# A change to a kernel

A Trainium2 kernel in raw Bass. Each change is traced through the code before it is run; then its result is given, and at the end why.

## The inputs

From the reference program:

~~~python
kernel_name = 'mk_lm_tower_d2_tok_ids256_r4_dab3f9'
~~~

The reference program's inputs, by name, type and shape:

~~~text
x: int32 [4, 1024]
L0_tok_W: float32 [64, 4360]
L0_ffn_ln1_w: float32 [64]
L0_ffn_ln2_w: float32 [64]
L0_ffn_wq: float32 [64, 64]
L0_ffn_wk: float32 [32, 64]
L0_ffn_wv: float32 [32, 64]
L0_ffn_wo: float32 [64, 64]
L0_ffn_router_w: float32 [8, 64]
L0_ffn_w1: float32 [8, 170, 64]
L0_ffn_w2: float32 [8, 64, 170]
L0_ffn_w3: float32 [8, 170, 64]
L1_attn_Wq: float32 [64, 64]
L1_attn_bq: float32 [64]
L1_attn_Wk: float32 [64, 64]
L1_attn_bk: float32 [64]
L1_attn_Wv: float32 [64, 64]
L1_attn_bv: float32 [64]
L1_ffn_router_w: float32 [32, 64]
L1_ffn_router_b: float32 [32]
L1_ffn_W1: float32 [32, 64, 16]
L1_ffn_b1: float32 [32, 16]
L1_ffn_W2: float32 [32, 16, 64]
L1_ffn_b2: float32 [32, 64]
~~~

## The kernel

This version passes the check below. Parts that the changes do not touch are left out, as marked.

~~~python
from contextlib import ExitStack
import concourse.bass as bass
import numpy as np
from concourse import mybir
F32 = mybir.dt.float32
F32R = mybir.dt.float32r
BF16 = mybir.dt.bfloat16
I32 = mybir.dt.int32
U32 = mybir.dt.uint32
ALU = mybir.AluOpType
ACT = mybir.ActivationFunctionType
AX = mybir.AxisListType
P = 128
B, L, D = 4, 1024, 64
VOCAB = 4360
T = L // P
HALF = 512
C = L // HALF
TH = T // C
NH, NKV, HD = 4, 2, 16
NE, TOPK, HID = 8, 2, int(8 / 3 * D)
EH = NE * HID
MT = -(-EH // P)
E1, H1 = 32, 16
M1 = E1 * H1 // P
LN_EPS, RMS_EPS = 1e-5, 1e-6
NEG = -1e30
COLS = {}
_at = 0
for _name, _n in (("qk", 96), ("qk_swapped", 96), ("v", 32), ("router", NE), ("w1", EH), ("w3", EH),
                  ("q2", P), ("k2", P), ("v2", D), ("router2", E1), ("w1_2", E1 * H1)):
    COLS[_name] = (_at, _at + _n)
    _at += _n
WCOLS = _at
GROUP1 = (0, COLS["v"][1])
GROUP2 = (COLS["router"][0], COLS["w3"][1])
GROUP3 = (COLS["q2"][0], WCOLS)
def causal_tiles(width_of):
    out = []
    for blk in range(T):
        for c in range(C):
            w = width_of(blk, c)
            if w > 0:
                n = min(NH, HALF // w)
                n = {1: 1, 2: 2, 3: 2, 4: 4}[n]
                out += [(blk, c, w, tuple(range(h, h + n))) for h in range(0, NH, n)]
    return out
MAX_TILES = causal_tiles(lambda blk, c: min(HALF, P * (blk + 1) - HALF * c))
PROB_TILES = causal_tiles(lambda blk, c: min(HALF, HALF * (c + 1) - P * blk))
NMAX, NPROB = len(MAX_TILES), len(PROB_TILES)
NSELF = T * C
NRING = 8
NHID = 8
FILLS = 7
DVE_EMBED, DVE_FRONT = 3, 16
DVE_ROUTE, DVE_BACK = 13, 23
def steps_of(tiles):
    out, step, inside = [], -1, 0
    for u, tile in enumerate(tiles):
        inside = inside + 1 if u and tiles[u - 1][:2] == tile[:2] else 0
        step += inside % 2 == 0
        out.append(step)
    return out
MAX_STEP, PROB_STEP = steps_of(MAX_TILES), steps_of(PROB_TILES)
def parts(name, n):
    return ["%s.%d" % (name, k) for k in range(n)]
EMBED = ["emb", "rstd1", "x1", "x1T", "x1H", "x1L"] + parts("attn1", T + 1)
ATTEND = ["c1", "h1", "rstd2", "x2", "rrms2", "x2d", "x2T", "x2H", "x2L", "qk.0", "qk.1", "qk.2", "qkh", "qkl", "v"] \
    + parts("max", MAX_STEP[-1] + 1) + ["negm"] + parts("prob", PROB_STEP[-1] + 2) \
    + ["heads", "y", "yT", "wo", "x3", "rrms3", "x3d"]
ROUTE = ["x3T", "x3H", "x3L", "router", "lmax", "top2", "weights", "rwT", "rwL"]
EXPERTS = parts("moe", MT * C + 1) + ["moe_out", "h2", "rstd4", "x4", "x4T", "x4H", "x4L", "q2", "q2L", "v2", "k2", "k2L"] \
    + parts("max3", T) + ["negm3"] + parts("attn3", T + 1) \
    + ["c3", "h3", "rstd5", "x5", "x5T", "x5H", "x5L", "lg5", "top1", "othersT", "chosen"]
FINISH = parts("ffn5", M1 + 1) + ["out", "h4", "store"]
def alternate(a, b):
    both = [((k + 0.5) / len(x), n, step) for n, x in enumerate((a, b)) for k, step in enumerate(x)]
    return [step for _, _, step in sorted(both)]
def beside(a, b, *ends):
    out, i, j = [], 0, 0
    for end_a, end_b in (*ends, (a[-1], b[-1])):
        i1, j1 = a.index(end_a) + 1, b.index(end_b) + 1
        out += alternate(a[i:i1], b[j:j1])
        i, j = i1, j1
    return out
ATTEND_BESIDE_EXPERTS = beside(
    ATTEND, EXPERTS,
    ("v", "moe.17"), ("max.19", "k2L"), ("negm", "max3.3"), ("prob.8", "negm3"), ("prob.20", "attn3.8"))
EMBED_BESIDE_FINISH = beside(EMBED, FINISH + ROUTE)
EMBED_BESIDE_ROUTE = beside(EMBED, ROUTE)
def take_steps(order, *stages):
    coming = [next(stage, None) for stage in stages]
    for name in order:
        for n, stage in enumerate(stages):
            while coming[n] == name:
                coming[n] = next(stage, None)
    assert coming == [None] * len(stages), coming
def pipeline(eng, embed, attend, route, experts, finish):
    take_steps(EMBED, embed(0))
    take_steps(ATTEND, attend(0))
    take_steps(EMBED_BESIDE_ROUTE, embed(1), route(0))
    with eng.Fori(1, B - 1, 1) as i:
        take_steps(ATTEND_BESIDE_EXPERTS, attend(i), experts((i, -1)))
        take_steps(EMBED_BESIDE_FINISH, embed((i, 1)), finish((i, -1)), route(i))
    take_steps(ATTEND_BESIDE_EXPERTS, attend(B - 1), experts(B - 2))
    take_steps(FINISH + ROUTE, finish(B - 2), route(B - 1))
    take_steps(EXPERTS, experts(B - 1))
    take_steps(FINISH, finish(B - 1))
def first(i):
    return isinstance(i, int) and i == 0
def at(eng, i, per, n):
    if isinstance(i, int):
        return i * per + n
    if isinstance(i, tuple):
        i, ahead = i
        n += ahead * per
    if n == 0:
        eng.reg_alu(WAIT_REGISTER[eng.engine], i * per, 1, ALU.max)
    else:
        eng.reg_alu(WAIT_REGISTER[eng.engine], i * per, n, ALU.add)
    return WAIT_REGISTER[eng.engine]
WAIT_REGISTER = {}
def tower(nc, a, out):
    ctx = ExitStack()
    with ctx:
        def sb(name, shape, dt=F32):
            return ctx.enter_context(nc.sbuf_tensor(name, shape, dt))
        def ps(name, shape, dt=F32):
            return ctx.enter_context(nc.psum_tensor(name, shape, dt))
# ... lines 130 to 151 left out
        negm_dram = nc.dram_tensor("negm_rows", (NH * T, P), F32, kind="Internal").ap()
        negm3_dram = nc.dram_tensor("negm3_rows", (T, P), F32, kind="Internal").ap()
        def wait_apart(eng, sem, count):
            eng.wait_ge(signal["started"], 1)
            eng.wait_ge(sem, count)
        def weight(name, lo=0, n=None):
            c0, c1 = COLS[name]
            return w_s[:, c0 + lo:(c1 if n is None else c0 + lo + n)]
# ... lines 160 to 171 left out
        prob = sb("prob", [P, NRING, HALF])
# ... lines 173 to 193 left out
        ot = sb("ot", [P, L])
# ... lines 195 to 213 left out
        ub = sb("ub", [P, 2, HALF])
        hid = sb("hid", [P, NHID, HALF])
        w_f = hid[:].rearrange("p r n -> p (r n)")[:, 0:WCOLS]
        mt = sb("mt", [P, HALF])
# ... lines 218 to 223 left out
        weights = bxd[:].rearrange("p (u t) r d -> p u (t r d)", u=2)
        qh = sb("qh", [P, L], F32R)
        ql = sb("ql", [D + 1, L], F32R)
        ka = sb("ka", [P, L], F32R)
        k2 = sb("k2", [D + 1, L], F32R)
        v2 = sb("v2", [P, T, D])
        sums = sa
        bprob = hid
        mx3 = sb("mx3", [P, C, T])
        m3 = sb("m3", [P, T])
        negm3 = sb("negm3", [T, P], F32R)
        brsum = sb("brsum", [P, TH, C])
        batt = sb("batt", [P, T, D])
        h3 = sb("h3", [P, T, D])
        lg5 = sb("lg5", [P, T, E1])
        top8b = sb("top8b", [P, T, 8])
        topib = sb("topib", [P, T, 8], U32)
        topfb = sb("topfb", [P, T])
        others = sb("others", [P, T, E1])
        otherst = sb("otherst", [E1, L], BF16)
        chosent = sa[0:E1].rearrange("p c n -> p (c n)")
        mt2 = mt
        h4 = sb("h4", [P, T, D])
        fw = ps("fw", [P, 2, HALF])
        fo = ps("fo", [P, 2, HALF])
        bw = ps("bw", [P, 2, HALF])
        bo = ps("bo", [P, 2, HALF])
        attn1_ring = (fw[:, 0, :], fw[:, 1, :], fo[:, 0, :])
        max_ring = (fw[:, 0, :], fw[:, 1, :], fo[:, 1, :])
        max3_ring = (bw[:, 0, :], bw[:, 1, :], bo[:, 1, :])
        ffn5_ring = (bw[:, 0, :], bw[:, 1, :], bo[:, 0, :])
        names = """started ident_loaded const_loaded w1_loaded w2_loaded w_scaled w_high w_split w_ready const_cast filled spread_copied v1_zeroed
            idx_loaded emb_gathered emb_used step_f step_b
            var1 rstd1 x1_ready x1T hh1 aa1 ll1 aal1 s1 e1 pv1 h1_ready
            var2 rstd2 ssq2 rrms2 x2_ready x2T hh2 ll2 qk_ps rope_used qk_ready qkh_ready qkl_ready
            v_ps v_ready spread_done sm max_used max_ready maxT negm_ready negm_stored negm_placed negm3_stored
            s2 e2 pv2 ot_ready otT y_ready yT yt_ready wo_ps x3_ready ssq3 rrms3 x3_done
            x3T hh3 ll3 lg_ps lmax_ready ex_ready rw_ready rwT wth_ready wt_ready
            moe_a moe_b moe_w silu ub_ready hid_ready w2_step moe_out mt_ready mtT h2_ready
            var4 rstd4 x4_ready x4T hh4 ll4 q_ps qh_ready ql_ready k_ps ka_ready k2_ready kal_ready
            v2_ps v2_ready sm3 max3_used m3_ready c1_ready c1T sum3_pool sum3_dve c3_ready c3T m3T negm3_ready negm3_placed
            s3 e3 pv3 h3_ready var5 rstd5 x5_ready x5T hh5 ll5 lg5_ps others_ready othersT
            otherst_ready chosent_ready s5 hid5_ready w5_step out5 mt5_ready mt5T h4_ready h4_free
            """.split()
        signal = {n: ctx.enter_context(nc.semaphore(n)) for n in names}
        def dup(ap):
            return ap.unsqueeze(2).to_broadcast([P, ap.shape[1], D])
        def by_half(x):
            return x.rearrange("p (c t) d -> p t c d", c=C)
        block = ctx.enter_context(nc.Block())
        @block.sync
        def _(sp):
            WAIT_REGISTER[sp.engine] = sp.alloc_register("wait_value")
# ... lines 277 to 280 left out
            early = [ (ident16, a["ident16"]), (mask_qk, a["mask_qk"]),
                     (mask_kq, a["mask_kq"]), (cos, a["cos"]), (sin, a["sin"]), (wo, a["wo"]), (iota, a["iota"]),
                     *((dst, a["spread"][:, c0:c1]) for c0, c1, dst in spread_f), (block16, a["block16"]), (w2_2, a["w2_2"]), (b1_2, a["b1_2"]),
                     (b2_2, a["b2_2"]), (bq, a["bq"]), (bk, a["bk"])]
            for dst, src in early:
                sp.dma_start(dst[:], src).then_inc(signal["const_loaded"], 16)
            sp.dma_start(bv[:], a["bv"].partition_broadcast(P)).then_inc(signal["const_loaded"], 16)
            sp.dma_start(rb[:], a["rb"].partition_broadcast(P)).then_inc(signal["const_loaded"], 16)
# ... lines 289 to 291 left out
            def embed(i):
                yield from ()
            def attend(i):
                yield "qkh"
                def spread_rows(dst, src):
                    sp.dma_start(dst.bitcast(F32), src.bitcast(F32)).then_inc(signal["spread_done"], 16)
                sp.wait_ge(signal["qkh_ready"], at(sp, i, C, C))
                for r in (0, 2):
# ... lines 300 to 316 left out
            def route(i):
                yield from ()
            def experts(i):
                yield "negm3"
                sp.wait_ge(signal["negm3_ready"], at(sp, i, 1, 1))
                sp.dma_start(negm3_dram, negm3[:].bitcast(F32)).then_inc(signal["negm3_stored"], 16)
                sp.wait_ge(signal["negm3_stored"], at(sp, i, 16, 16))
                sp.dma_start(ql[D:D + 1, :].bitcast(F32), negm3_dram.rearrange("(o t) n -> o (t n)", o=1)) \
                    .then_inc(signal["negm3_placed"], 16)
            def finish(i):
                yield "store"
                sp.wait_ge(signal["h4_ready"], at(sp, i, 1, 1))
                b = i[0] + i[1] if isinstance(i, tuple) else i
                sp.dma_start(out[bass.ds(b, 1)].rearrange("b (t p) d -> p (b t) d", p=P), h4[:]) \
                    .then_inc(signal["h4_free"], 16)
# ... lines 332 to 334 left out
        def _(pool):
            WAIT_REGISTER[pool.engine] = pool.alloc_register("wait_value")
            pool.memset(minus_half[:], -0.5).then_inc(signal["started"], 1)
            def load_tokens(b):
                pool.dma_start(idx[:], a["x"][bass.ds(b, 1)].rearrange("b p t -> p (b t)")) \
                    .then_inc(signal["idx_loaded"], 16)
                wait_apart(pool, signal["idx_loaded"], at(pool, b, 16, 16))
            def gather(t):
                pool.indirect_dma_start(emb[:, t, :], None, a["table"], bass.IndirectOffsetOnAxis(idx[:, t:t + 1], 0)) \
                    .then_inc(signal["emb_gathered"], 16)
            def power(i, ready, v, dst, done):
                wait_apart(pool, ready, at(pool, i, 1, 1))
                pool.tensor_tensor(dst[:], v[:], minus_half[:], ALU.pow).then_inc(done, 1)
            def embed(i):
                yield "rstd1"
                power(i, signal["var1"], veps, rstd, signal["rstd1"])
# ... lines 351 to 363 left out
            def route(i):
                yield from ()
            def experts(i):
                for u in range(MT * C):
# ... lines 368 to 370 left out
                    if u >= NHID:
                        pool.wait_ge(signal["w2_step"], at(pool, i, MT, (u - NHID) // C + 1))
                    pool.wait_ge(signal["spread_copied"], at(pool, i, MT * C, u + 1))
                    pool.tensor_tensor(hid[0:n, u % NHID, :], ub[0:n, u % 2, :], weights[0:n, u % 2, :], ALU.mult) \
# ... lines 375 to 377 left out
                for j in range(1, T):
# ... lines 379 to 381 left out
                    else:
                        pool.wait_ge(signal["sum3_pool"], at(pool, i, T - 1, j - 1))
                    pool.wait_ge(signal["e3"], at(pool, i, NSELF, C * j + 0 + 1))
                    before = bprob[:, 0, :] if j == 1 else sums[:, 0, :]
                    pool.tensor_tensor(sums[:, 0, :], before, bprob[:, (C * j + 0) % NHID, :], ALU.add) \
# ... lines 387 to 389 left out
            def finish(i):
                yield from ()
# ... lines 392 to 404 left out
        def _(act):
            WAIT_REGISTER[act.engine] = act.alloc_register("wait_value")
            def copy(dst, src):
                return act.activation(dst, src, ACT.Copy)
            def high(i, ready, psum, dst, done):
                for c in range(C):
                    act.wait_ge(ready, at(act, i, C, c + 1))
                    copy(dst[:, HALF * c:HALF * c + HALF], psum[:, c, :]).then_inc(done, 1)
            def embed(i):
                yield "x1H"
                for c in range(C):
                    half = slice(HALF * c, HALF * c + HALF)
                    act.wait_ge(signal["x1T"], at(act, i, C, c + 1))
                    copy(hh[:, half], fo[:, c, :]).then_inc(signal["hh1"], 1)
                    copy(aa[:, half], fo[:, c, :]).then_inc(signal["aa1"], 1)
                for u in range(NSELF):
                    j, c = u // C, u % C
                    yield "attn1.%d" % j
                    act.wait_ge(signal["s1"], at(act, i, NSELF, u + 1))
                    if u >= NRING:
                        act.wait_ge(signal["pv1"], at(act, i, T, (u - NRING) // C + 1))
                    act.activation(prob[:, u % NRING, :], attn1_ring[u % 3], ACT.Exp, scale=1.0 / 8,
                                   accum_out=esum1[:, j, c:c + 1]).then_inc(signal["e1"], 1)
            def attend(i):
                yield "c1"
                act.wait_ge(signal["pv1"], at(act, i, T, T))
                copy(ot[:, 0:HALF], fo[:, 1, :]).then_inc(signal["c1_ready"], 1)
                if first(i):
                    act.wait_ge(signal["const_loaded"], 16 * 17)
                    for c0, c1, src in spread_f:
                        copy(spread[:, c0:c1], src).then_inc(signal["const_cast"], 1)
                    act.wait_ge(signal["filled"], FILLS)
                yield "x2H"
                high(i, signal["x2T"], fo, hh, signal["hh2"])
                yield "qkh"
                for c in range(C):
                    act.wait_ge(signal["qk_ready"], at(act, i, C, c + 1))
                    copy(qkh[:, HALF * c:HALF * c + HALF], qk[:, HALF * c:HALF * c + HALF]).then_inc(signal["qkh_ready"], 1)
                yield "v"
                act.wait_ge(signal["v_ps"], at(act, i, 1, 1))
                copy(v1[:, :, :, 0:HD], fo[:, 0, 0:T * 32].rearrange("p (t g d) -> p t g d", t=T, g=NKV)) \
                    .then_inc(signal["v_ready"], 1)
                yield "negm"
                act.wait_ge(signal["maxT"], at(act, i, 1, 1))
                act.activation(negm[:], fo[0:NH * T, 1, 0:P], ACT.Copy, scale=-1.0).then_inc(signal["negm_ready"], 1)
                for u, (j, c, w, heads) in enumerate(PROB_TILES):
                    yield "prob.%d" % PROB_STEP[u]
                    act.wait_ge(signal["s2"], at(act, i, NPROB, u + 1))
                    if u >= NRING:
                        act.wait_ge(signal["pv2"], at(act, i, NPROB, u - NRING + 1))
                    n = w * len(heads)
                    act.activation(prob[:, u % NRING, 0:n], fw[:, u % 2, 0:n], ACT.Exp, scale=0.25) \
                        .then_inc(signal["e2"], 1)
                yield "heads"
                act.wait_ge(signal["pv2"], at(act, i, NPROB, NPROB))
                for c in range(C):
                    copy(ot[:, HALF * c:HALF * c + HALF], fo[:, c, :]).then_inc(signal["ot_ready"], 1)
                yield "yT"
                for c in range(C):
                    act.wait_ge(signal["yT"], at(act, i, C, c + 1))
                    copy(yt[:, HALF * c:HALF * c + HALF], fo[0:D, c, :]).then_inc(signal["yt_ready"], 1)
            def route(i):
                yield "x3H"
                high(i, signal["x3T"], bo, bhh, signal["hh3"])
                yield "lmax"
                act.wait_ge(signal["lmax_ready"], at(act, i, 1, 1))
                act.activation(ex[:], lg[:], ACT.Exp).then_inc(signal["ex_ready"], 1)
                yield "rwT"
                for c in range(C):
                    act.wait_ge(signal["rwT"], at(act, i, C, c + 1))
                    copy(wt[0:NE, HALF * c:HALF * c + HALF], bo[0:NE, c, :]).then_inc(signal["wth_ready"], 1)
            def experts(i):
                def silu(u):
                    n = min(P, EH - u // C * P)
                    act.wait_ge(signal["moe_a"], at(act, i, MT * C, u + 1))
                    if u >= 2:
                        act.wait_ge(signal["ub_ready"], at(act, i, MT * C, u - 1))
                    act.activation(sa[0:n, u % 2, :], bw[0:n, 0, :], ACT.Silu).then_inc(signal["silu"], 1)
                for u in range(MT * C):
                    yield "moe.%d" % u
                    n = min(P, EH - u // C * P)
                    if u == 0:
                        silu(0)
# ... lines 488 to 490 left out
                    if u >= 2:
                        act.wait_ge(signal["hid_ready"], at(act, i, MT * C, u - 1))
                    copy(weights[0:n, u % 2, :], bo[0:n, 0, :]).then_inc(signal["spread_copied"], 1)
                yield "moe_out"
                act.wait_ge(signal["w2_step"], at(act, i, MT, MT))
                copy(mt[:], bo[:, 1, :]).then_inc(signal["mt_ready"], 1)
                yield "x4H"
                high(i, signal["x4T"], bo, bhh, signal["hh4"])
                yield "q2"
                for c in range(C):
                    half = slice(HALF * c, HALF * c + HALF)
                    act.wait_ge(signal["q_ps"], at(act, i, C, c + 1))
                    act.activation(qh[:, half], bw[:, c, :], ACT.Identity, bias=bq[:, 0:1]).then_inc(signal["qh_ready"], 1)
                yield "k2"
                for c in range(C):
                    half = slice(HALF * c, HALF * c + HALF)
                    act.wait_ge(signal["k_ps"], at(act, i, C, c + 1))
                    act.activation(ka[:, half], bw[:, c, :], ACT.Identity, bias=bk[:, 0:1]).then_inc(signal["ka_ready"], 1)
                    act.activation(k2[0:D, half], bw[0:D, c, :], ACT.Identity, bias=bk[0:D, 0:1]) \
                        .then_inc(signal["k2_ready"], 1)
                yield "negm3"
                act.wait_ge(signal["m3T"], at(act, i, 1, 1))
                act.activation(negm3[:], bo[0:T, 1, 0:P], ACT.Copy, scale=-1.0).then_inc(signal["negm3_ready"], 1)
                for u in range(NSELF):
                    j = u // C
                    yield "attn3.%d" % j
                    act.wait_ge(signal["s3"], at(act, i, NSELF, u + 1))
                    if u >= NHID:
                        before = j - NHID // C
                        act.wait_ge(signal["pv3"], at(act, i, T, before + 1))
                        act.wait_ge(signal[("sum3_pool", "sum3_dve")[u % C]], at(act, i, T - 1, max(before, 1)))
                    act.activation(bprob[:, u % NHID, :], bw[:, u % 2, :], ACT.Exp, scale=1.0 / 8).then_inc(signal["e3"], 1)
                yield "c3"
                act.wait_ge(signal["pv3"], at(act, i, T, T))
                copy(mt[:], bo[:, 0, :]).then_inc(signal["c3_ready"], 1)
                yield "x5H"
                high(i, signal["x5T"], bo, bhh, signal["hh5"])
                yield "othersT"
                for c in range(C):
                    act.wait_ge(signal["othersT"], at(act, i, C, c + 1))
                    copy(otherst[:, HALF * c:HALF * c + HALF], bo[0:E1, c, :]).then_inc(signal["otherst_ready"], 1)
            def finish(i):
                for u in range(M1 * C):
                    yield "ffn5.%d" % (u // C)
                    act.wait_ge(signal["s5"], at(act, i, M1 * C, u + 1))
                    if u >= NHID:
                        act.wait_ge(signal["w5_step"], at(act, i, M1, (u - NHID) // C + 1))
                    act.activation(hid[:, u % NHID, :], ffn5_ring[u % 3], ACT.Relu, bias=b1_2[:, u // C:u // C + 1]) \
                        .then_inc(signal["hid5_ready"], 1)
                yield "out"
                act.wait_ge(signal["w5_step"], at(act, i, M1, M1))
                act.activation(mt2[:], bo[:, 1, :], ACT.Relu).then_inc(signal["mt5_ready"], 1)
            pipeline(act, embed, attend, route, experts, finish)
        @block.vector
        def _(dve):
            WAIT_REGISTER[dve.engine] = dve.alloc_register("wait_value")
            dve.memset(ks[96:128, :].bitcast(F32), 1.0).then_inc(signal["filled"], 1)
            dve.memset(k2[D:D + 1, :].bitcast(F32), 1.0).then_inc(signal["filled"], 1)
            dve.memset(h4[:], 0.0).then_inc(signal["h4_free"], 16)
            def prepare_weights():
                dve.wait_ge(signal["w1_loaded"], 16 * 3)
                for k, (c0, c1) in enumerate((GROUP1, GROUP2)):
                    dve.tensor_scalar(w_f[:, c0:c1], w_f[:, c0:c1], lnw[:, k:k + 1], None, ALU.mult) \
                        .then_inc(signal["w_scaled"], 1)
                dve.wait_ge(signal["w_scaled"], 2)
                dve.tensor_copy(w_s[:], w_f[:]).then_inc(signal["w_high"], 1)
                dve.wait_ge(signal["w_high"], 1)
                dve.tensor_tensor(w_s[D:P, :], w_f[D:P, :], w_s[D:P, :].bitcast(F32), ALU.subtract) \
                    .then_inc(signal["w_ready"], 1)
            def low(i, ready, psum, high_of, dst, done, rows=slice(0, P)):
                for c in range(C):
                    half = slice(HALF * c, HALF * c + HALF)
                    dve.wait_ge(ready, at(dve, i, C, c + 1))
                    dve.tensor_tensor(dst[rows, half], psum[rows, c, :], high_of[rows, half].bitcast(F32),
                                      ALU.subtract).then_inc(done, 1)
            count = {}
            def link(ins, i, which="f", apart=False):
                count[which] += 1
                sem, per = (signal["step_f"], DVE_FRONT) if which == "f" else (signal["step_b"], DVE_BACK)
                ins.then_inc(sem, 1)
                if apart:
                    wait_apart(dve, sem, at(dve, i, per, count[which]))
                else:
                    dve.wait_ge(sem, at(dve, i, per, count[which]))
            def moments(i, src, st, m, v, which):
                for t in range(T):
                    ins = dve.bn_stats(st[:, t, :], src[:, t, :])
                link(ins, i, which, apart=True)
                for t in range(T):
                    ins = dve.bn_aggr(m[:, t, :], st[:, t, :])
                link(ins, i, which)
                return dve.tensor_scalar(v[:], m[:, :, 1], LN_EPS, None, ALU.add)
            def norm_back(i, src, rstd_done, done):
                dve.wait_ge(rstd_done, at(dve, i, 1, 1))
                for t in range(T):
                    ins = dve.tensor_scalar(bxd[:, t, :, :], src[:, t, :].unsqueeze(1).to_broadcast([P, 2, D]),
                                            bmv[:, t, 0:1], brstd[:, t:t + 1], ALU.subtract, ALU.mult)
                ins.then_inc(done, 1)
# ... lines 589 to 613 left out
            def attend(i):
                count["f"] = DVE_EMBED
                yield "h1"
                dve.wait_ge(signal["e1"], at(dve, i, NSELF, NSELF))
                link(dve.tensor_tensor(den1[:], esum1[:, :, 0], esum1[:, :, 1], ALU.add), i)
                link(dve.reciprocal(rsum[:], den1[:]), i)
# ... lines 620 to 635 left out
                def squares(src, ssq):
                    link(dve.tensor_tensor(sq[:], src[:], src[:], ALU.mult), i)
                    link(dve.tensor_reduce(ssum[:], sq[:], AX.X, ALU.add), i)
                    dve.tensor_scalar(veps[:], ssum[:], 1.0 / D, RMS_EPS, ALU.mult, ALU.add).then_inc(ssq, 1)
                def rms(src, rrms, dst, done):
                    dve.wait_ge(rrms, at(dve, i, 1, 1))
                    for r in range(2):
                        ins = dve.tensor_tensor(dst[:, :, r, :], src[:], dup(rstd[:]), ALU.mult)
                    ins.then_inc(done, 1)
# ... lines 645 to 649 left out
                for c in range(C):
                    half = slice(HALF * c, HALF * c + HALF)
                    yield "qk.%d" % (c + 1)
                    dve.wait_ge(signal["qk_ps"], at(dve, i, C, c + 1))
                    dve.tensor_tensor(rope_a[:, c, :], fw[0:96, 0, :], cos[:, half], ALU.mult).then_inc(signal["rope_used"], 1)
                    dve.tensor_tensor(rope_b[:, c, :], fw[0:96, 1, :], sin[:, half], ALU.mult).then_inc(signal["rope_used"], 1)
                    dve.wait_ge(signal["rope_used"], at(dve, i, 2 * C, 2 * c + 2))
                    dve.tensor_tensor(qk[:, half], rope_a[:, c, :], rope_b[:, c, :], ALU.add).then_inc(signal["qk_ready"], 1)
# ... lines 658 to 735 left out
            def experts(i):
# ... lines 737 to 774 left out
                for u in range(NSELF):
                    yield "max3.%d" % (u // 2)
                    dve.wait_ge(signal["sm3"], at(dve, i, NSELF, u + 1))
                    dve.tensor_reduce(mx3[:, u % C, u // C:u // C + 1], max3_ring[u % 3], AX.X, ALU.max) \
                        .then_inc(signal["max3_used"], 1)
                yield "negm3"
                dve.wait_ge(signal["max3_used"], at(dve, i, NSELF, NSELF))
                dve.tensor_tensor(m3[:], mx3[:, 0, :], mx3[:, 1, :], ALU.max).then_inc(signal["m3_ready"], 1)
                for j in range(1, T):
                    yield "attn3.%d" % j
                    if j > 1:
                        dve.wait_ge(signal["sum3_dve"], at(dve, i, T - 1, j - 1))
                    dve.wait_ge(signal["e3"], at(dve, i, NSELF, C * j + 1 + 1))
                    before = bprob[:, 1, :] if j == 1 else sums[:, 1, :]
                    dve.tensor_tensor(sums[:, 1, :], before, bprob[:, (C * j + 1) % NHID, :], ALU.add) \
# ... lines 790 to 822 left out
            def finish(i):
                yield "h4"
                dve.wait_ge(signal["h4_free"], at(dve, i, 16, 16))
                dve.wait_ge(signal["mt5T"], at(dve, i, 1, 1))
                dve.tensor_tensor(by_half(h4[:]), bw[:, 0, :].rearrange("p (t c d) -> p t c d", t=TH, c=C),
                                  by_half(h3[:]), ALU.add).then_inc(signal["h4_ready"], 1)
            pipeline(dve, embed, attend, route, experts, finish)
        @block.tensor
        def _(pe):
            WAIT_REGISTER[pe.engine] = pe.alloc_register("wait_value")
            pe.wait_ge(signal["ident_loaded"], 16)
            def transposes(src, psum, done):
                for t in range(T):
                    ins = pe.transpose(psum[:, t // TH, P * (t % TH):P * (t % TH) + P],
                                       src[:, t, :, :].rearrange("p r d -> p (r d)"), ident[:])
                    if t % TH == TH - 1:
                        ins.then_inc(done, 1)
            def project(dst, w, h, l, c):
                half = slice(HALF * c, HALF * c + HALF)
                pe.matmul(dst, w, h[:, half], start=True, stop=False)
                return pe.matmul(dst, w, l[:, half], start=False, stop=True)
            def project_rows(dst, w, h, l, t):
                pe.matmul(dst, h[:, P * t:P * t + P], w, start=True, stop=False)
                return pe.matmul(dst, l[:, P * t:P * t + P], w, start=False, stop=True)
            def weigh(psum, pr, values, ring, j):
                for c in range(C):
                    ins = pe.matmul(psum[D * c:D * c + D, :], values, pr[:, (C * j + c) % ring, :],
                                    start=(j == 0), stop=(j == T - 1), skip_group_check=True,
                                    tile_position=(0, D * c))
                return ins
            def back_rows(src, psum):
                for t in range(TH):
                    ins = pe.transpose(psum[:, P * t:P * t + P], src[:, P * t:P * t + P], ident[:])
                return ins
            def embed(i):
# ... lines 858 to 860 left out
                def scores1(u):
                    j, c = u // C, u % C
                    if u < C:
                        pe.wait_ge(signal["ll1"], at(pe, i, C, c + 1))
                        pe.wait_ge(signal["aal1"], at(pe, i, C, c + 1))
                    if u >= 3:
                        pe.wait_ge(signal["e1"], at(pe, i, NSELF, u - 2))
                    project(attn1_ring[u % 3], aa[:, P * j:P * j + P], hh, ll, c).then_inc(signal["s1"], 1)
                for j in range(T + 1):
# ... lines 870 to 873 left out
                    if j >= 1:
                        pe.wait_ge(signal["e1"], at(pe, i, NSELF, C * j))
                        weigh(fo[:, 1, :], prob, xd[:, j - 1, 0, :], NRING, j - 1).then_inc(signal["pv1"], 1)
            def attend(i):
                yield "c1"
                pe.wait_ge(signal["c1_ready"], at(pe, i, 1, 1))
                back_rows(ot, fo[:, 0, :]).then_inc(signal["c1T"], 1)
                if first(i):
                    pe.wait_ge(signal["w_ready"], 1)
# ... lines 883 to 887 left out
                pe.wait_ge(signal["x2_ready"], at(pe, i, 1, 1))
                transposes(xd, fo, signal["x2T"])
                for c in range(C):
                    yield "qk.%d" % c
                    pe.wait_ge(signal["ll2"], at(pe, i, C, c + 1))
                    if c:
                        pe.wait_ge(signal["rope_used"], at(pe, i, 2 * C, 2 * c))
                    project(fw[0:96, 0, :], weight("qk"), hh, ll, c)
                    project(fw[0:96, 1, :], weight("qk_swapped"), hh, ll, c).then_inc(signal["qk_ps"], 1)
                yield "v"
                for t in range(T):
                    ins = project_rows(fo[:, 0, 32 * t:32 * t + 32], weight("v"), hh, ll, t)
                ins.then_inc(signal["v_ps"], 1)
                yield "max.0"
                pe.wait_ge(signal["spread_done"], at(pe, i, 16 * 15, 16 * 15))
                for u, (j, c, w, heads) in enumerate(MAX_TILES):
                    yield "max.%d" % MAX_STEP[u]
                    if u < 3:
                        pe.wait_ge(signal["rope_used"], at(pe, i, 2 * C, 2 * C))
                    else:
                        pe.wait_ge(signal["max_used"], at(pe, i, NMAX, u - 2))
                    diagonal = HALF * c + w == P * (j + 1)
                    for n, h in enumerate(heads):
                        dst = max_ring[u % 3][:, n * w:n * w + w]
                        if diagonal:
                            pe.matmul(dst[:, w - P:w], ident16[:], mask_qk[:], start=True, stop=False,
                                      skip_group_check=True)
                        ins = pe.matmul(dst, qs[0:96, h, P * j:P * j + P], ks[0:96, HALF * c:HALF * c + w],
                                        start=not diagonal, stop=True, skip_group_check=True)
                    ins.then_inc(signal["sm"], 1)
                yield "negm"
                pe.wait_ge(signal["max_ready"], at(pe, i, 1, 1))
                pe.wait_ge(signal["hh2"], at(pe, i, C, C))
                pe.transpose(fo[0:NH * T, 1, 0:P], mxt[:].rearrange("p h t -> p (h t)"), ident[:]).then_inc(signal["maxT"], 1)
                yield "prob.0"
                pe.wait_ge(signal["negm_placed"], at(pe, i, 16, 16))
                pe.wait_ge(signal["v_ready"], at(pe, i, 1, 1))
                def scores2(u):
                    j, c, w, heads = PROB_TILES[u]
                    if u >= 2:
                        pe.wait_ge(signal["e2"], at(pe, i, NPROB, u - 1))
                    q0 = HALF * (c + 1) - w
                    diagonal = q0 == P * j
                    for n, h in enumerate(heads):
                        dst = fw[:, u % 2, n * w:n * w + w]
                        if diagonal:
                            pe.matmul(dst[:, 0:P], ident16[:], mask_kq[:], start=True, stop=False,
                                      skip_group_check=True)
                        ins = pe.matmul(dst, ks[0:97, P * j:P * j + P], qs[0:97, h, q0:q0 + w],
                                        start=not diagonal, stop=True, skip_group_check=True)
                    ins.then_inc(signal["s2"], 1)
                def weigh2(u):
                    j, c, w, heads = PROB_TILES[u]
                    pe.wait_ge(signal["e2"], at(pe, i, NPROB, u + 1))
                    for n, h in enumerate(heads):
                        ins = pe.matmul(fo[32 * h:32 * h + 32, c, HALF - w:HALF], v1[:, j, h // 2, :],
                                        prob[:, u % NRING, n * w:n * w + w], start=(j == 0),
                                        stop=(j == TH * (c + 1) - 1), skip_group_check=True,
                                        tile_position=(0, 32 * h))
                    ins.then_inc(signal["pv2"], 1)
                ends = [u for u in range(NPROB) if u == NPROB - 1 or PROB_TILES[u][:2] != PROB_TILES[u + 1][:2]]
                waiting = []
                for u in range(NPROB):
                    yield "prob.%d" % PROB_STEP[u]
                    scores2(u)
                    if u in ends:
                        for v in waiting:
                            weigh2(v)
                        waiting = [v for v in range(NPROB) if PROB_TILES[v][:2] == PROB_TILES[u][:2]]
                yield "prob.%d" % (PROB_STEP[-1] + 1)
                for v in waiting:
                    weigh2(v)
                yield "heads"
                pe.wait_ge(signal["ot_ready"], at(pe, i, C, C))
                for t in range(T):
                    ins = pe.transpose(fo[:, t // TH, P * (t % TH):P * (t % TH) + P], ot[:, P * t:P * t + P], ident[:])
                    if t % TH == TH - 1:
                        ins.then_inc(signal["otT"], 1)
                yield "yT"
                for t in range(T):
                    if t % TH == 0:
                        wait_apart(pe, signal["y_ready"], at(pe, i, C, t // TH + 1))
                    ins = pe.transpose(fo[0:D, t // TH, P * (t % TH):P * (t % TH) + P], y[:, t, :], ident[:])
                    if t % TH == TH - 1:
                        ins.then_inc(signal["yT"], 1)
                yield "wo"
                for t in range(T):
                    if t % TH == 0:
                        pe.wait_ge(signal["yt_ready"], at(pe, i, C, t // TH + 1))
                    ins = pe.matmul(fw[:, 0, D * t:D * t + D], yt[:, P * t:P * t + P], wo[:], start=True, stop=True)
                ins.then_inc(signal["wo_ps"], 1)
            def route(i):
# ... lines 980 to 984 left out
                for t in range(T):
                    ins = project_rows(bw[:, 0, NE * t:NE * t + NE], weight("router"), bhh, bll, t)
                ins.then_inc(signal["lg_ps"], 1)
                yield "rwT"
# ... lines 989 to 993 left out
            def experts(i):
                yield "moe.0"
                pe.wait_ge(signal["wt_ready"], at(pe, i, C, C))
                def experts_out(m):
                    pe.wait_ge(signal["hid_ready"], at(pe, i, MT * C, C * m + C))
                    n = min(P, EH - m * P)
                    for c in range(C):
                        ins = pe.matmul(bo[D * c:D * c + D, 1, :], w2[0:n, m, :], hid[0:n, (C * m + c) % NHID, :],
                                        start=(m == 0), stop=(m == MT - 1), skip_group_check=True,
                                        tile_position=(0, D * c))
                    ins.then_inc(signal["w2_step"], 1)
                    return ins
                def gates(u):
                    m, n = u // C, min(P, EH - u // C * P)
                    if u >= 1:
                        pe.wait_ge(signal["silu"], at(pe, i, MT * C, u))
                    project(bw[0:n, 0, :], weight("w1", P * m, n), bhh, bll, u % C).then_inc(signal["moe_a"], 1)
                def linears(u):
                    m, n = u // C, min(P, EH - u // C * P)
                    if u >= 1:
                        pe.wait_ge(signal["ub_ready"], at(pe, i, MT * C, u))
                    project(bw[0:n, 1, :], weight("w3", P * m, n), bhh, bll, u % C).then_inc(signal["moe_b"], 1)
                gates(0)
                linears(0)
                for u in range(MT * C):
# ... lines 1019 to 1025 left out
                    pe.matmul(bo[0:n, 0, :], spread[:, P * m:P * m + n], wt[:, HALF * c:HALF * c + HALF],
                              start=True, stop=True).then_inc(signal["moe_w"], 1)
                    if c == 0 and m >= 2:
                        experts_out(m - 2)
# ... lines 1030 to 1035 left out
                pe.wait_ge(signal["mt_ready"], at(pe, i, 1, 1))
                back_rows(mt, bw[:, 0, :]).then_inc(signal["mtT"], 1)
                yield "x4T"
                pe.wait_ge(signal["x4_ready"], at(pe, i, 1, 1))
# ... lines 1040 to 1042 left out
                for c in range(C):
                    pe.wait_ge(signal["ll4"], at(pe, i, C, c + 1))
                    project(bw[:, c, :], weight("q2"), bhh, bll, c).then_inc(signal["q_ps"], 1)
                yield "v2"
                for t in range(T):
                    ins = project_rows(bo[:, 0, D * t:D * t + D], weight("v2"), bhh, bll, t)
                ins.then_inc(signal["v2_ps"], 1)
                yield "k2"
                for c in range(C):
                    pe.wait_ge(signal["ql_ready"], at(pe, i, C, c + 1))
                    project(bw[:, c, :], weight("k2"), bhh, bll, c).then_inc(signal["k_ps"], 1)
                for u in range(NSELF):
                    j, c = u // C, u % C
                    yield "max3.%d" % (u // 2)
                    if u < 3:
                        pe.wait_ge(signal["kal_ready"], at(pe, i, C, c + 1))
                        pe.wait_ge(signal["k2_ready"], at(pe, i, C, c + 1))
                    else:
                        pe.wait_ge(signal["max3_used"], at(pe, i, NSELF, u - 2))
                    pe.matmul(max3_ring[u % 3], qh[:, P * j:P * j + P], ka[:, HALF * c:HALF * c + HALF],
                              start=True, stop=True).then_inc(signal["sm3"], 1)
                yield "negm3"
                pe.wait_ge(signal["m3_ready"], at(pe, i, 1, 1))
                pe.transpose(bo[0:T, 1, 0:P], m3[:], ident[:]).then_inc(signal["m3T"], 1)
                yield "attn3.0"
                pe.wait_ge(signal["negm3_placed"], at(pe, i, 16, 16))
                pe.wait_ge(signal["v2_ready"], at(pe, i, 1, 1))
                def scores3(u):
                    j, c = u // C, u % C
                    half = slice(HALF * c, HALF * c + HALF)
                    if u >= 2:
                        pe.wait_ge(signal["e3"], at(pe, i, NSELF, u - 1))
                    pe.matmul(bw[:, u % 2, :], ka[:, P * j:P * j + P], qh[:, half], start=True, stop=False)
                    pe.matmul(bw[:, u % 2, :], k2[:, P * j:P * j + P], ql[:, half], start=False, stop=True) \
                        .then_inc(signal["s3"], 1)
                for j in range(T + 1):
                    yield "attn3.%d" % j
                    if j < T:
                        for c in range(C):
                            scores3(C * j + c)
                    if j >= 1:
                        pe.wait_ge(signal["e3"], at(pe, i, NSELF, C * j))
                        weigh(bo[:, 0, :], bprob, v2[:, j - 1, :], NHID, j - 1).then_inc(signal["pv3"], 1)
                yield "c3"
                pe.wait_ge(signal["c3_ready"], at(pe, i, 1, 1))
                back_rows(mt, bw[:, 0, :])
                pe.wait_ge(signal["sum3_pool"], at(pe, i, T - 1, T - 1))
                pe.wait_ge(signal["sum3_dve"], at(pe, i, T - 1, T - 1))
                for c in range(C):
                    for t in range(TH):
                        n = C * t + c
                        ins = pe.matmul(bw[:, 1, n:n + 1], sums[:, c, P * t:P * t + P], ones[:], start=True, stop=True)
                ins.then_inc(signal["c3T"], 1)
                yield "x5T"
                pe.wait_ge(signal["x5_ready"], at(pe, i, 1, 1))
# ... lines 1098 to 1100 left out
                for t in range(T):
                    ins = project_rows(bw[:, 0, E1 * t:E1 * t + E1], weight("router2"), bhh, bll, t)
                ins.then_inc(signal["lg5_ps"], 1)
                yield "othersT"
# ... lines 1105 to 1109 left out
            def finish(i):
                def experts2_out(m):
                    pe.wait_ge(signal["hid5_ready"], at(pe, i, M1 * C, C * m + C))
                    for c in range(C):
                        ins = pe.matmul(bo[D * c:D * c + D, 1, :], w2_2[:, m, :], hid[:, (C * m + c) % NHID, :],
                                        start=False, stop=(m == M1 - 1), skip_group_check=True,
                                        tile_position=(0, D * c))
                    ins.then_inc(signal["w5_step"], 1)
# ... lines 1118 to 1123 left out
                for u in range(M1 * C):
# ... lines 1125 to 1132 left out
                    pe.matmul(ffn5_ring[u % 3], block16[:, P * m:P * m + P], otherst[:, half],
                              start=False, stop=True).then_inc(signal["s5"], 1)
                    if c == 1 and m >= 1:
                        experts2_out(m - 1)
# ... lines 1137 to 1139 left out
                pe.wait_ge(signal["mt5_ready"], at(pe, i, 1, 1))
                back_rows(mt2, bw[:, 0, :]).then_inc(signal["mt5T"], 1)
            pipeline(pe, embed, attend, route, experts, finish)
def constants():
# ... lines 1144 to 1155 left out
    return {
# ... lines 1157 to 1160 left out
        "cos": np.ascontiguousarray(np.tile(np.cos(emb).T, (6, 1))),
        "sin": np.ascontiguousarray(np.tile((np.sin(emb) * sign).T, (6, 1))),
        "iota": np.tile(np.arange(E1, dtype=np.float32), (P, 1)),
# ... lines 1164 to 1168 left out
    def swapped(w):
        n = w.shape[0] // HD
        return w.reshape(n, 2, HD // 2, D)[:, ::-1].reshape(n * HD, D)
# ... lines 1172 to 1191 left out
def kernel(**inputs):
    import concourse.bacc as bacc
    from concourse.bass_utils import run_bass_kernel_spmd
    nc = bacc.Bacc("TRN2", target_bir_lowering=False, num_devices=1)
    given = {k: np.asarray(x) for k, x in inputs.items()}
    arrays = {k: np.ascontiguousarray(x) for k, x in {**layout(given), **constants()}.items()}
    aps = {k: nc.dram_tensor(f"in_{k}", x.shape, mybir.dt.from_np(x.dtype), kind="ExternalInput").ap()
           for k, x in arrays.items()}
    out = nc.dram_tensor("out", (B, L, D), F32, kind="ExternalOutput").ap()
    tower(nc, aps, out)
    r = run_bass_kernel_spmd(nc, [{f"in_{k}": x for k, x in arrays.items()}], core_ids=[0])
    return r.results[0]["out"]
~~~

## The check

Each version is built for the chip and then run in the instruction-level simulator with its race detector on. The run must end, and the outputs must be finite and agree with the reference within bounds. A version can fail by a data race, a semaphore race, a deadlock, NaN or inf, wrong values, a read of memory that it has not written, or a refusal by the build. The simulator fills memory that was never written with NaN and refuses most reads of bytes that still belong to an earlier tile.

## Change 1, to the kernel above

~~~diff
--- before.py
+++ after.py
@@ -46,7 +46,8 @@
                 out += [(blk, c, w, tuple(range(h, h + n))) for h in range(0, NH, n)]
     return out
 MAX_TILES = causal_tiles(lambda blk, c: min(HALF, P * (blk + 1) - HALF * c))
-PROB_TILES = causal_tiles(lambda blk, c: min(HALF, HALF * (c + 1) - P * blk))
+PROB_TILES = sorted(causal_tiles(lambda blk, c: min(HALF, HALF * (c + 1) - P * blk)), key=lambda tile: tile[1])
+SECOND = [tile[1] for tile in PROB_TILES].index(1)
 NMAX, NPROB = len(MAX_TILES), len(PROB_TILES)
 NSELF = T * C
 NRING = 8
@@ -250,8 +251,11 @@
         bo = ps("bo", [P, 2, HALF])
         attn1_ring = (fw[:, 0, :], fw[:, 1, :], fo[:, 0, :])
         max_ring = (fw[:, 0, :], fw[:, 1, :], fo[:, 1, :])
-        max3_ring = (bw[:, 0, :], bw[:, 1, :], bo[:, 1, :])
+        prob_ring = ((fw[:, 0, :], fw[:, 1, :], fo[:, 1, :]), (fw[:, 0, :], fw[:, 1, :], fo[:, 0, :]))
+        attn3_ring = max3_ring = (bw[:, 0, :], bw[:, 1, :], bo[:, 1, :])
         ffn5_ring = (bw[:, 0, :], bw[:, 1, :], bo[:, 0, :])
+        def prob_bank(u):
+            return prob_ring[0][u % 3] if u < SECOND else prob_ring[1][(u - SECOND) % 3]
         names = """started ident_loaded const_loaded w1_loaded w2_loaded w_scaled w_high w_split w_ready const_cast filled spread_copied v1_zeroed
             idx_loaded emb_gathered emb_used step_f step_b
             var1 rstd1 x1_ready x1T hh1 aa1 ll1 aal1 s1 e1 pv1 h1_ready
@@ -452,13 +456,15 @@
                     act.wait_ge(signal["s2"], at(act, i, NPROB, u + 1))
                     if u >= NRING:
                         act.wait_ge(signal["pv2"], at(act, i, NPROB, u - NRING + 1))
+                    if u == SECOND + 2:
+                        act.wait_ge(signal["pv2"], at(act, i, NPROB, SECOND))
+                        copy(ot[:, 0:HALF], fo[:, 0, :]).then_inc(signal["ot_ready"], 1)
                     n = w * len(heads)
-                    act.activation(prob[:, u % NRING, 0:n], fw[:, u % 2, 0:n], ACT.Exp, scale=0.25) \
+                    act.activation(prob[:, u % NRING, 0:n], prob_bank(u)[:, 0:n], ACT.Exp, scale=0.25) \
                         .then_inc(signal["e2"], 1)
                 yield "heads"
                 act.wait_ge(signal["pv2"], at(act, i, NPROB, NPROB))
-                for c in range(C):
-                    copy(ot[:, HALF * c:HALF * c + HALF], fo[:, c, :]).then_inc(signal["ot_ready"], 1)
+                copy(ot[:, HALF:L], fo[:, 1, :]).then_inc(signal["ot_ready"], 1)
                 yield "yT"
                 for c in range(C):
                     act.wait_ge(signal["yT"], at(act, i, C, c + 1))
@@ -519,7 +525,7 @@
                         before = j - NHID // C
                         act.wait_ge(signal["pv3"], at(act, i, T, before + 1))
                         act.wait_ge(signal[("sum3_pool", "sum3_dve")[u % C]], at(act, i, T - 1, max(before, 1)))
-                    act.activation(bprob[:, u % NHID, :], bw[:, u % 2, :], ACT.Exp, scale=1.0 / 8).then_inc(signal["e3"], 1)
+                    act.activation(bprob[:, u % NHID, :], attn3_ring[u % 3], ACT.Exp, scale=1.0 / 8).then_inc(signal["e3"], 1)
                 yield "c3"
                 act.wait_ge(signal["pv3"], at(act, i, T, T))
                 copy(mt[:], bo[:, 0, :]).then_inc(signal["c3_ready"], 1)
@@ -924,12 +930,16 @@
                 pe.wait_ge(signal["v_ready"], at(pe, i, 1, 1))
                 def scores2(u):
                     j, c, w, heads = PROB_TILES[u]
-                    if u >= 2:
-                        pe.wait_ge(signal["e2"], at(pe, i, NPROB, u - 1))
+                    if u == SECOND + 2:
+                        pe.wait_ge(signal["ot_ready"], at(pe, i, C, 1))
+                    elif u >= 2:
+                        gap = 2 if SECOND <= u < SECOND + 2 else 3
+                        if u >= gap:
+                            pe.wait_ge(signal["e2"], at(pe, i, NPROB, u - gap + 1))
                     q0 = HALF * (c + 1) - w
                     diagonal = q0 == P * j
                     for n, h in enumerate(heads):
-                        dst = fw[:, u % 2, n * w:n * w + w]
+                        dst = prob_bank(u)[:, n * w:n * w + w]
                         if diagonal:
                             pe.matmul(dst[:, 0:P], ident16[:], mask_kq[:], start=True, stop=False,
                                       skip_group_check=True)
@@ -949,6 +959,10 @@
                 waiting = []
                 for u in range(NPROB):
                     yield "prob.%d" % PROB_STEP[u]
+                    if u == SECOND:
+                        for v in waiting:
+                            weigh2(v)
+                        waiting = []
                     scores2(u)
                     if u in ends:
                         for v in waiting:
@@ -1070,10 +1084,10 @@
                 def scores3(u):
                     j, c = u // C, u % C
                     half = slice(HALF * c, HALF * c + HALF)
-                    if u >= 2:
-                        pe.wait_ge(signal["e3"], at(pe, i, NSELF, u - 1))
-                    pe.matmul(bw[:, u % 2, :], ka[:, P * j:P * j + P], qh[:, half], start=True, stop=False)
-                    pe.matmul(bw[:, u % 2, :], k2[:, P * j:P * j + P], ql[:, half], start=False, stop=True) \
+                    if u >= 3:
+                        pe.wait_ge(signal["e3"], at(pe, i, NSELF, u - 2))
+                    pe.matmul(attn3_ring[u % 3], ka[:, P * j:P * j + P], qh[:, half], start=True, stop=False)
+                    pe.matmul(attn3_ring[u % 3], k2[:, P * j:P * j + P], ql[:, half], start=False, stop=True) \
                         .then_inc(signal["s3"], 1)
                 for j in range(T + 1):
                     yield "attn3.%d" % j
~~~

### Trace

1. The diff, hunk by hunk.
   - `PROB_TILES` is sorted by its half `c`. `SECOND` is the index of the first tile with c = 1.
   - `prob_ring` gives two rings of three banks (fw0, fw1, fo1, then fw0, fw1, fo0). `attn3_ring` is the same tuple as `max3_ring` (bw0, bw1, bo1). `prob_bank(u)` picks a bank.
   - ScalarE `attend`: at `u == SECOND + 2` a new wait on `pv2` and a copy of fo0 to `ot[:, 0:HALF]` that raises `ot_ready`. The Exp reads `prob_bank(u)`. "heads" keeps only the copy of fo1.
   - ScalarE `experts`: the Exp of attention 3 reads `attn3_ring[u % 3]`.
   - TensorE `scores2`: new waits on `ot_ready` or `e2`, and a new destination.
   - TensorE loop: at `u == SECOND`, the waiting `weigh2` calls are flushed.
   - TensorE `scores3`: the ring grows from two banks to three and the `e3` wait moves by one.

2. Tile numbers. For c = 0 the widths are 512, 384, 256, 128 at blk 0 to 3, which gives 4 + 4 + 2 + 1 = 11 tiles. For c = 1 the widths are 512 at blk 0 to 4, then 384, 256, 128, giving 20 + 4 + 2 + 1 = 27. So NPROB = 38 and SECOND = 11. Steps: a group of four takes two steps, the others one, so 6 + 14 = 20 steps, 0 to 19. The groups are the same as before the sort, so `prob.8` and `prob.20` in `beside` still exist. The names hold.

3. Does the sort break the accumulation? `weigh2` uses `start=(j == 0)` and `stop=(j == TH * (c + 1) - 1)`. Within each c the blocks still run upward, j = 0 has w = 512 and covers the bank, and head h writes quadrant h. The Trainium skill's PSUM page says a first matmul clears the bits over its bank and quadrants only. Half 0 accumulates in fo0 while scores use fo1, and half 1 the reverse, so no score lands in an open accumulator of its own half. Closed.

4. Is fo1 free at u = 2, which has no `e2` wait (gap 3, 2 < 3)? Before the loop TensorE waits for `negm_placed`. Its issuing lines are left out in part. ScalarE's `negm` copy reads fo1 and raises `negm_ready`. The max tiles in fo1 were consumed before `max_ready`. Nothing printed contradicts the order.

5. Bank reuse in the first half. u = 3 goes to fw0, last used by u = 0, with `e2 >= 1`. u = 10 goes to fw1, last used by u = 7, with `e2 >= 8`. Both waits cover the reader.

6. The crossing. u = 11 goes to fw0, last used by u = 9. Gap 2 gives `e2 >= 10`, which covers it. u = 12 goes to fw1, last used by u = 10, with `e2 >= 11`, which covers it. fo1 held u = 8 last, and `weigh2(11)` waits for `e2 >= 12` before it overwrites fo1. u = 14 goes to fw0 with `e2 >= 12`, after u = 11. Banks are ordered here.

7. Does the flush satisfy `pv2`? Group u = 0 to 3 is weighed after scores 7, group 4 to 7 after scores 9, group 8 to 9 after scores 10, and at u = 11 `weigh2(10)` runs before `scores2(11)`. That makes `pv2` = 11 once `e2` is 11. ScalarE at u = 8 needs `pv2 >= 1` and at u = 10 needs `pv2 >= 3`. All are reachable. After the flush `waiting = []`, and at u = 14, the end of the next group, nothing is weighed twice.

8. Now u = 13 = SECOND + 2, whose bank is fo0. TensorE in `scores2(13)` executes first `pe.wait_ge(signal["ot_ready"], at(pe, i, C, 1))`. For i = 0 that is `ot_ready >= 1`. Only afterwards does it issue the matmuls whose last one does `.then_inc(signal["s2"], 1)`. Each call raises `s2` once, so before it `s2` is 13.

9. Who raises `ot_ready`? In the printed code there are two places, both on ScalarE: the new copy at u = 13, and the copy in "heads", which follows the whole loop. So the first increment is the one at u = 13.

10. Does ScalarE reach that copy? Its body for u = 13 runs in this order: `act.wait_ge(signal["s2"], at(act, i, NPROB, u + 1))`, which is `s2 >= 14`; then `pv2 >= 6`; then the branch `if u == SECOND + 2:` with `pv2 >= 11` and the copy. The first wait asks for the fourteenth score tile, the very tile that `scores2(13)` produces. ScalarE's queue is strict FIFO by the Trainium skill's PSUM page, and the wait stands ahead of the copy in its stream.

11. Can anything else break the ring? TensorE holds at `ot_ready >= 1` with `s2` = 13. ScalarE finishes Exps 0 to 12, so `e2` = 13, and holds at `s2 >= 14`. No other printed engine raises `s2` or `ot_ready`. The pass is `attend(0)`, before any loop, and no earlier pass has left surplus counts: the semaphores count upward from 0. The same cycle would meet every batch. Each waits for the other for ever, on every schedule.

12. The rest, briefly. `scores3`: u = 3 reuses bw0 with `e3 >= 1`; u = 15 reuses bw0 of u = 12 with `e3 >= 13`. The third bank bo1 last held the `m3T` transpose, which ScalarE read before `negm3_ready`; `experts` on sync stores only after that, and TensorE waits for `negm3_placed`. `weigh` uses bo0, so there is no clash. At "c3" all Exps are behind `pv3`, so bw0 and bw1 are free. Operands are PSUM reads on ScalarE and fp32 matmul outputs on TensorE, of unchanged kinds.

13. Weighing. The bank waits of steps 4 to 7 and 12 close on the printed lines, and nothing new suggests a refusal by the build on operand rules. The certain fault is steps 8 to 11: at u = 13 of batch 0, `scores2` waits for a copy that stands behind a wait for that same `scores2`. The forecast is a deadlock, in the first attention pass.

Verdict before the run: it deadlocks (chance of passing: 2 in 100).

### Result

The version deadlocked.

~~~text
DeadlockException: Deadlock detected!
simulate(): machine quiescent with 53 timeline(s) still parked — deadlock:
  core 0 I-105: parked on SemWait { wait: SyncWait { sync_type: semaphore, id: 141, ant_name: Some("qkh_ready"), wait_mode: sem_ge_reg, wait_value: None, wait_reg: Some("SP_wait_value") }, receive_overhead_ns: 0 }
  core 0 I-2429: parked on SemWait { wait: SyncWait { sync_type: semaphore, id: 158, ant_name: Some("otT"), wait_mode: sem_ge_imm, wait_value: Some(2), wait_reg: None }, receive_overhead_ns: 7 }
  core 0 I-256: parked on SemWait { wait: SyncWait { sync_type: semaphore, id: 164, ant_name: Some("ssq3"), wait_mode: sem_ge_imm, wait_value: Some(1), wait_reg: None }, receive_overhead_ns: 35 }
[cut]
~~~

## Trying a fix

Steps 8 to 11 found it. The printed message is cut before any "s2" or "ot_ready" line; "otT" >= 2 waits downstream of the stalled attention. A repair can let ScalarE copy fo0 before waiting for s2 >= 14, while TensorE keeps its ot_ready guard on that bank.

~~~diff
--- before.py
+++ after.py
@@ -454,10 +454,10 @@
                 for u, (j, c, w, heads) in enumerate(PROB_TILES):
                     yield "prob.%d" % PROB_STEP[u]
+                    if u == SECOND + 2:
+                        act.wait_ge(signal["pv2"], at(act, i, NPROB, SECOND))
+                        copy(ot[:, 0:HALF], fo[:, 0, :]).then_inc(signal["ot_ready"], 1)
                     act.wait_ge(signal["s2"], at(act, i, NPROB, u + 1))
                     if u >= NRING:
                         act.wait_ge(signal["pv2"], at(act, i, NPROB, u - NRING + 1))
-                    if u == SECOND + 2:
-                        act.wait_ge(signal["pv2"], at(act, i, NPROB, SECOND))
-                        copy(ot[:, 0:HALF], fo[:, 0, :]).then_inc(signal["ot_ready"], 1)
                     n = w * len(heads)
                     act.activation(prob[:, u % NRING, 0:n], prob_bank(u)[:, 0:n], ACT.Exp, scale=0.25) \
~~~

TensorE flushes weigh2(10) before scores2(11), so pv2 reaches 11 without tile 13. ScalarE then copies fo0 and raises ot_ready, which frees scores2(13) and the rest. Later ring waits count banks correctly, and every Exp finds its pv2 count reachable. The remaining risk is a left-out reader of fo or ot, or a fault in the widened attention 3 ring that the deadlock hid; both seem unlikely. Chance of passing: 90 in 100.

The patched version passed the check.

The pass confirms that the cycle is gone and that no second fault shows in the simulator; the patched version was not run on a chip. The patch cures the fault by order alone: the same copy and waits stand earlier, TensorE's `ot_ready` guard stays, and no part of the change is given up. The `attn3_ring` hunk passed together with the rest and was not tested alone.

## Why change 1 failed

The rule comes from the code: a wait in an engine's stream holds everything behind it, so an increment that another engine needs first has to stand before that wait. Before the change the scores of attention 2 used only `fw`, and both copies that raise `ot_ready` stood in "heads", so no score waited for `ot_ready`. A chip would hang too (not run); the PSUM page's strict FIFO for ScalarE gives no way round.

The trace in hindsight. The forecast was right, by the right cause.

Steps 8 to 10 decided it, and they hold. Recounting confirms 11 + 27 = 38 tiles, steps 0 to 19, `pv2` = 11 after the flush, `pv2 >= 6` at u = 13, and the bank waits of steps 5, 6 and 12.

Step 4 rests partly on left-out lines, for what precedes `negm_placed`, so step 13 claims too much where it says that the bank waits of step 4 close on the printed lines. The patched version keeps the same rings and TensorE waits, so its run settles in the simulator the bank doubts of steps 3 to 6 and 12; it says nothing about the chip.

To carry over. When one engine waits for an increment that another engine raises, such as that of a copy that frees a bank, check that the increment stands in the other engine's stream before any wait for work that the first engine issues only after the increment.
